# A change to a kernel

A Trainium2 kernel in raw Bass. Each change is traced through the code before it is run; then its result is given, and at the end why.

## The inputs

The reference program's inputs, by name, type and shape:

~~~text
L0_attn_x: float32 [4, 1024, 128]
L0_attn_qkv_w: float32 [384, 128]
L0_attn_proj_w: float32 [128, 128]
L0_attn_proj_b: float32 [128]
L0_attn_slopes: float32 [16]
L0_ffn_gate: float32 [8, 128]
L0_ffn_corr_bias: float32 [8]
L0_ffn_w1: float32 [8, 64, 64]
L0_ffn_w2: float32 [8, 64, 64]
L0_ffn_fc1_w: float32 [64, 128]
L0_ffn_fc2_w: float32 [128, 64]
L0_ffn_up_w: float32 [512, 128]
L0_ffn_down_w: float32 [128, 512]
~~~

## The kernel

This version passes the check below. Parts that the changes do not touch are left out, as marked.

~~~python
from contextlib import ExitStack
import numpy as np
import concourse.bass as bass
from concourse import mybir
F32 = mybir.dt.float32
F32R = mybir.dt.float32r
BF16 = mybir.dt.bfloat16
ALU = mybir.AluOpType
ACT = mybir.ActivationFunctionType
AX = mybir.AxisListType
P = 128
BATCH, SEQ, DIM = 4, 1024, 128
HEADS = 16
HD = DIM // HEADS
# ... lines 15 to 21 left out
CHUNK = 512
TILES = CHUNK // P
CHUNKS = BATCH * SEQ // CHUNK
HALVES = SEQ // CHUNK
GH = 4
HG = HEADS // GH
NGRP = BATCH * HG
KT = SEQ // P
PARTS = 3
# ... lines 31 to 33 left out
QK_ROWS = PARTS * PARTS * HD
SHIFT_ROW = QK_ROWS
PLAIN_K = SHIFT_ROW + PARTS
BIAS_ROW = 96
BIAS_ROWS = PARTS + KT * PARTS + PARTS
# ... lines 39 to 43 left out
UNITS = KT * GH
ROUTE_STEPS = 15
QKV_COL = P
ROT_COL = QKV_COL + 3 * DIM
IN_COL = ROT_COL + 2 * DIM
W_COLS = IN_COL + HIDDEN
class Chunk:
    def __init__(self, pair, k):
# ... lines 52 to 55 left out
        self.seen = self.batch + 1
        self.loads_ahead = not (isinstance(self.n, int) and self.n + 2 >= CHUNKS)
        self.at_least = self.n if isinstance(pair, int) else 2 + k
# ... lines 59 to 66 left out
        body(Chunk(pair, 1), False)
    body(Chunk(BATCH - 1, 0), False)
    body(Chunk(BATCH - 1, 1), True)
    tail(Chunk(BATCH - 1, 1))
def shape_constants():
    c = {}
    inv = (1.0 / np.float32(10000.0) ** (np.arange(0, HD, 2, dtype=np.float32) / np.float32(HD))).astype(np.float32)
    ang = (np.arange(SEQ, dtype=np.float32)[None, :] * inv[:, None]).astype(np.float32)
    rows = np.arange(P) % HD % HALF
    cos, sin = np.cos(ang.astype(np.float64))[rows], np.sin(ang.astype(np.float64))[rows]
    c["rope"] = np.stack([cos * SCALE, sin * SCALE, cos, sin], 1).astype(np.float32)
    pos = np.arange(SEQ)
    block, r = pos // P, pos % P
    part = np.arange(BIAS_ROWS) % PARTS
    kside, qside = np.zeros((BIAS_ROWS, SEQ)), np.zeros((BIAS_ROWS, SEQ))
    kside[:PARTS], qside[:PARTS] = r, 1.0
    for j in range(KT):
        at = PARTS * (1 + j)
        kside[at:at + PARTS] = P * (block - j)
        qside[at:at + PARTS] = block == j
    kside[-PARTS:], qside[-PARTS:] = 1.0, -r
    c["biasrows"] = np.stack([qside, kside], 1).astype(np.float32)
    sel = np.zeros((BIAS_ROWS, 2, 4), np.float32)
    for row in range(BIAS_ROWS):
        last = row >= BIAS_ROWS - PARTS
        sel[row, 0, 3 if last else part[row]] = 1.0
        sel[row, 1, part[row] if last else 3] = 1.0
    c["biassel"] = sel.reshape(BIAS_ROWS, 8)
    key, query = np.arange(P)[:, None], np.arange(P)[None, :]
    c["diag"] = np.stack([np.minimum(key - query, 0), np.minimum(query - key, 0)], 1).astype(np.float32)
    tri = np.tril(np.ones((EXPERTS, EXPERTS), np.float32), -1)
    c["earlier"] = np.broadcast_to(tri.reshape(1, -1), (P, EXPERTS * EXPERTS)).copy()
    c["ident"] = np.eye(P, dtype=np.float32)
    c["headsum"] = (np.arange(P)[:, None] // HD == np.arange(HEADS)[None, :]).astype(np.float32)
    return c
def program(nc, io, consts, out):
    ctx = ExitStack()
    with ctx:
        def sb(name, shape, dt=F32):
            return ctx.enter_context(nc.sbuf_tensor(name, shape, dt))
        def sem(name):
            return ctx.enter_context(nc.semaphore(name))
        x1_dram = nc.dram_tensor("x1_scratch", [BATCH * SEQ, DIM], F32)
        part_dram = [nc.dram_tensor(f"{n}_parts", [PARTS, BATCH * DIM, SEQ], BF16) for n in "qk"]
        shift_dram = nc.dram_tensor("shift_parts", [PARTS, BATCH * HEADS, SEQ], BF16)
        v_dram = nc.dram_tensor("v_scratch", [NGRP, P, KT, GH * VW], F32)
        o_dram = nc.dram_tensor("o_scratch", [BATCH * HEADS, VW, SEQ], F32)
        x_tiles = io["L0_attn_x"].rearrange("b (h t p) c -> (b h) p t c", p=P, t=TILES)
        x1_tiles = x1_dram[:, :].rearrange("(n t p) c -> n p t c", p=P, t=TILES)
        out_tiles = out.rearrange("b (h t p) c -> (b h) p t c", p=P, t=TILES)
        part_chunk = [d[:, :].rearrange("a (b c) (h t) -> b h c a t", b=BATCH, h=HALVES) for d in part_dram]
        part_group = [d[:, :].rearrange("a (g j d) t -> g a d j t", j=GH, d=HD) for d in part_dram]
        shift_group = shift_dram[:, :, :].rearrange("a (g j) t -> g a j t", j=GH)
        shift_heads = shift_dram[:, :, :].rearrange("a (b h) t -> a h b t", b=BATCH)
        shift_rows = shift_dram[:, :, :].rearrange("a (g j) (q r) -> g (j q) a r", j=GH, r=P)
        v_chunk = v_dram[:, :, :, :].rearrange("(b g) p (h k) c -> b h p g (k c)", b=BATCH, h=HALVES)
        v_group = v_dram[:, :, :, :]
        o_group = o_dram[:, :, :].rearrange("(g j) r t -> g j r t", j=GH)
        rden_dram = nc.dram_tensor("rden_scratch", [BATCH * HEADS, SEQ], F32)
        den_batch = o_dram[:, :, :].rearrange("(b j) r (e t) -> b j e r t", b=BATCH, t=P)[:, :, :, HD, :]
        rden_batch = rden_dram[:, :].rearrange("(b j) (e t) -> b j e t", b=BATCH, t=P)
        rden_chunk = rden_dram[:, :].rearrange("(b j) (h t) -> b h j t", b=BATCH, h=HALVES)
        o_chunk = o_dram[:, :, :].rearrange("(b j) r (h t) -> b h j r t", b=BATCH, h=HALVES)
        ident = sb("ident", [P, P])
        earlier = sb("earlier", [P, EXPERTS, EXPERTS])
        corr = sb("corr", [P, EXPERTS])
        proj_bias = sb("proj_bias", [P, DIM])
        w_hi = sb("w_hi", [P, W_COLS], F32R)
        w_lo = sb("w_lo", [P, W_COLS], F32R)
        w_out = sb("w_out", [P, HT, DIM])
        proj_t = sb("proj_t", [P, DIM])
        headsum = sb("headsum", [P, HEADS], BF16)
        norm_max = sb("norm_max", [HEADS, 2, CHUNKS])
        bound_ok = sb("bound_ok", [1, 1], mybir.dt.int32)
        head_scale = sb("head_scale", [P, BATCH * HEADS, 3])
        diag = sb("diag", [P, 2, P])
        bias_rows = sb("bias_rows", [P, 2, SEQ], BF16)
        bias_sel = sb("bias_sel", [P, 8])
        x_ln = sb("x_ln", [P, 2, TILES, DIM])
        rope = sb("rope", [P, 4, SEQ])
        q_op = [sb(f"q_op{i}", [P, GH, SEQ], BF16) for i in range(2)]
        k_op = [sb(f"k_op{i}", [P, GH, SEQ], BF16) for i in range(2)]
        ones = sb("ones", [HEADS, SEQ], BF16)
        x_in = sb("x_in", [P, 2, TILES, DIM])
        o_in = sb("o_in", [P, 2, CHUNK])
        rden = sb("rden", [P, 2, CHUNK])
        den_all = sb("den_all", [P, BATCH, P])
        den_rec = sb("den_rec", [P, BATCH, P])
        ln_loaded, rope_loaded = [sem("ln_loaded0"), sem("ln_loaded1")], sem("rope_loaded")
# ... lines 156 to 162 stand in the diff
            def tmp(name, shape, dt=F32):
                return own.enter_context(nc.sbuf_tensor(name, shape, dt))
            raw_up = tmp("raw_up", [P, ST, DIM])
            raw_w1 = tmp("raw_w1", [P, 4, LATENT])
            raw_w2 = tmp("raw_w2", [LATENT, EXPERTS, INTER])
            raw_fc1 = tmp("raw_fc1", [LATENT, DIM])
            raw_fc2 = tmp("raw_fc2", [P, LATENT])
            raw_down = tmp("raw_down", [P, SHARED])
            raw_gate = tmp("raw_gate", [EXPERTS, DIM])
            raw_qkv = tmp("raw_qkv", [P, 3, DIM])
            raw_proj = tmp("raw_proj", [P, DIM])
            w_all = tmp("w_all", [P, W_COLS])
            w1_t = tmp("w1_t", [LATENT, EXPERTS * INTER])
            fc2_t = tmp("fc2_t", [LATENT, DIM])
            headsum_f32 = tmp("headsum_f32", [P, HEADS])
            bias_f32 = tmp("bias_f32", [P, 2, SEQ])
            slope8 = tmp("slope8", [P, BATCH * HEADS])
            part_hi = tmp("part_hi", [P, BATCH * HEADS], BF16)
            part_mid = tmp("part_mid", [P, BATCH * HEADS], BF16)
            part_low = tmp("part_low", [P, BATCH * HEADS], BF16)
            rest1 = tmp("rest1", [P, BATCH * HEADS])
            rest2 = tmp("rest2", [P, BATCH * HEADS])
            bank = [own.enter_context(nc.psum_tensor(f"prep{i}", [P, CHUNK], F32)) for i in range(8)]
            prep_mm, prep_cp, prep_v = sem("prep_mm"), sem("prep_cp"), sem("prep_v")
            shared_in, w_whole, hi_ready = sem("shared_in"), sem("w_whole"), sem("hi_ready")
            known = IN_COL + SHARED
            gate_cols, qkv_cols, rot_cols = w_all[:, 0:P], w_all[:, QKV_COL:ROT_COL], w_all[:, ROT_COL:IN_COL]
            slopes = io["L0_attn_slopes"].rearrange("(a h) -> a h", a=1)
            br = slice(BIAS_ROW, FULL_K)
            fold_loads = [
                (ident[:, :], consts["ident"]),
                (raw_w1[:, :, :], io["L0_ffn_w1"].rearrange("(t e) i l -> (e i) t l", e=2)),
                (raw_w2[:, :, :], io["L0_ffn_w2"].rearrange("e l i -> l e i")),
                (raw_fc1[:, :], io["L0_ffn_fc1_w"]),
                (raw_fc2[:, :], io["L0_ffn_fc2_w"]),
            ]
            loads = [
                (raw_up[:, :, :], io["L0_ffn_up_w"].rearrange("(t p) c -> p t c", p=P)),
                (raw_down[:, :], io["L0_ffn_down_w"]),
                (raw_gate[:, :], io["L0_ffn_gate"]),
                (raw_qkv[:, :, :], io["L0_attn_qkv_w"].rearrange("(s p) c -> p s c", p=P)),
                (raw_proj[:, :], io["L0_attn_proj_w"]),
            ]
            table_loads = [
                (earlier[:, :, :], consts["earlier"].rearrange("p (a b) -> p a b", a=EXPERTS)),
                (corr[:, :], io["L0_ffn_corr_bias"].rearrange("(a h) -> a h", a=1).broadcast_to([P, EXPERTS])),
                (proj_bias[:, :], io["L0_attn_proj_b"].rearrange("(a h) -> a h", a=1).broadcast_to([P, DIM])),
                (slope8[:, :].rearrange("p (b h) -> p b h", b=BATCH), slopes.unsqueeze(1).broadcast_to([P, BATCH, HEADS])),
                (diag[:, :, :], consts["diag"]),
                (headsum_f32[:, :], consts["headsum"]),
                (bias_f32[br, :, :], consts["biasrows"]),
                (bias_sel[br, :], consts["biassel"]),
            ]
            @block.sync
            def _(sp):
                for dst, src in fold_loads:
                    sp.dma_start(dst, src).then_inc(f_loaded, 16)
                for dst, src in loads:
                    sp.dma_start(dst, src).then_inc(c_loaded, 16)
                for dst, src in table_loads:
                    sp.dma_start(dst, src).then_inc(t_loaded, 16)
                for n in range(2):
                    sp.dma_start(x_ln[:, n], x_tiles[n]).then_inc(ln_loaded[n], 16)
                sp.dma_start(rope[:, :, :], consts["rope"]).then_inc(rope_loaded, 16)
            @block.gpsimd
            def _(pool):
                for i in range(2):
                    nc.gpsimd.memset(q_op[i][64:BIAS_ROW], 0.0)
                    nc.gpsimd.memset(k_op[i][64:BIAS_ROW], 1.0)
                nc.gpsimd.memset(ones[:, :], 1.0)
            @block.scalar
            def _(act):
                act.wait_ge(prep_mm, 2)
                def copy(dst, src):
                    return nc.scalar.activation(dst, src, ACT.Copy)
                copy(w_all[:, IN_COL:known], bank[0][:, :]).then_inc(shared_in, 1)
                copy(w_out[:, 0:ST, :], bank[2][:, :].rearrange("p (t n) -> p t n", n=DIM))
                copy(proj_t[:, :], bank[7][:, 0:P])
                act.wait_ge(shared_in, 1)
                act.wait_ge(w_whole, 1)
# ... lines 243 to 269 left out
            def _(dve):
# ... lines 271 to 314 left out
                v.tensor_copy(w_out[:, ST:HT, :], bank[6][:, :].rearrange("p (t n) -> p t n", n=DIM))
# ... lines 316 to 321 left out
        token_pass(nc, sem, 1, locals())
        bound_shift(nc, sem, locals())
        exact_maxima(nc, sem, locals())
        attention(nc, sem, locals())
        token_pass(nc, sem, 2, locals())
def token_pass(nc, sem, number, env):
# ... lines 328 to 333 left out
    with ExitStack() as own:
        def sb(name, shape, dt=F32):
            return own.enter_context(nc.sbuf_tensor(f"p{number}_{name}", shape, dt))
        def ps(name, shape):
            return own.enter_context(nc.psum_tensor(f"p{number}_{name}", shape, F32))
        def s(name):
            return sem(f"p{number}_{name}")
        x = sb("x", [P, 2, TILES, DIM])
# ... lines 342 to 347 left out
        xn = sb("xn", [P, TILES, DIM])
        xn_t = sb("xn_t", [P, 2, 2, CHUNK], F32R)
        logit_t = sb("logit_t", [P, CHUNK])
# ... lines 351 to 367 left out
        relu = sb("relu", [P, HT, CHUNK])
        squared = sb("squared", [P, RT, CHUNK])
        hid = sb("hid", [P, HT, CHUNK])
        res = sb("res", [P, TILES, DIM])
        ps_t = ps("ps_t", [P, CHUNK])
        ps_g = ps("ps_g", [P, CHUNK])
        ps_h = ps("ps_h", [P, 2, CHUNK])
        ps_c = ps("ps_c", [P, CHUNK])
        ps_o = ps("ps_o", [P, TILES, DIM])
        ps_q = ps("ps_q", [P, 2, CHUNK])
# ... lines 378 to 388 left out
        if first:
            xn2 = sb("xn2", [P, TILES, DIM])
            xn2_t = sb("xn2_t", [P, 2, CHUNK], F32R)
            x_ln, ln_loaded, rope, rope_loaded = env["x_ln"], env["ln_loaded"], env["rope"], env["rope_loaded"]
            turn_a = sb("turn_a", [P, 2, CHUNK])
            turn_b = sb("turn_b", [P, 2, CHUNK])
            roped = sb("roped", [P, 2, CHUNK])
            left = sb("left", [P, 2, CHUNK])
            squares = sb("squares", [P, 2, CHUNK], BF16)
            parts = sb("parts", [P, 2, PARTS, CHUNK], BF16)
            v_ext = sb("v_ext", [P, HG, TILES, GH * VW])
# ... lines 400 to 406 left out
        else:
            x_in, o_in, rden, in_loaded = env["x_in"], env["o_in"], env["rden"], env["in_loaded"]
            x_biased = sb("x_biased", [P, TILES, DIM])
            o_norm = sb("o_norm", [P, CHUNK])
# ... lines 411 to 414 left out
        def _(sp):
            def load(c):
                if first:
                    sp.dma_start(x_ln[:, c.half], env["x_tiles"][c.n]).then_inc(ln_loaded[c.half], 16)
# ... lines 419 to 459 left out
        def _(pe):
# ... lines 461 to 528 left out
            def qkv(c):
                pe.wait_ge(xt2_ready, c.n + 1)
                for i, col in enumerate((QKV_COL, ROT_COL, QKV_COL + DIM, ROT_COL + DIM)):
# ... lines 532 to 537 left out
                for t in range(TILES):
                    col = QKV_COL + 2 * DIM
                    for i, (part, w) in enumerate(((0, w_hi), (1, w_hi), (0, w_lo))):
                        last = nc.tensor.matmul(ps_q[:, 0, t * P:(t + 1) * P], xn2_t[:, part, t * P:(t + 1) * P],
                                                w[:, col:col + DIM], start=(i == 0), stop=(i == 2))
                last.then_inc(v_made, 1)
            def norms(c):
# ... lines 545 to 547 left out
                for side in range(2):
                    last = nc.tensor.matmul(ps_q[0:HEADS, side, :], headsum[:, :], squares[:, side, :],
# ... lines 550 to 591 left out
        def _(act):
# ... lines 593 to 679 left out
            def tail(c):
                if first:
                    fill_bias_rows(on_scalar(nc), env, env["head_scale"], (env["q_op"][0], env["k_op"][0]))
# ... lines 683 to 742 left out
        def _(dve):
            v = nc.vector
            def moments(src, which, step, n):
# ... lines 746 to 758 left out
                v.tensor_scalar(var_in[:, which, :], var_n[:, which, :], 1.0 / DIM, EPS, ALU.mult,
# ... lines 760 to 768 left out
            def normalise_o(c):
                dve.wait_ge(in_loaded[c.half], 48 * c.seen)
# ... lines 771 to 773 left out
                v.tensor_tensor(o_norm[:, :], o_in[:, c.half, :], rden[:, c.half, :], ALU.mult).then_inc(o_ready, 1)
                v.tensor_tensor(x_biased[:, :, :], x_in[:, c.half],
                                proj_bias[:, :].unsqueeze(1).broadcast_to([P, TILES, DIM]),
                                ALU.add).then_inc(merged, 1)
            def merge(c):
# ... lines 779 to 782 left out
                v.tensor_tensor(x[:, c.half], x_biased[:, :, :], ps_q[:, 0, :].rearrange("p (t c) -> p t c", c=DIM),
# ... lines 784 to 796 left out
            def norm_source(c):
                return x_ln[:, c.half] if first else x[:, c.half]
            def norm_moments(c):
                if first:
                    dve.wait_ge(ln_loaded[c.half], 16 * c.seen)
# ... lines 802 to 877 left out
            def residual(c):
                dve.wait_ge(ffn_made, c.n + 1)
                if first:
                    dve.wait_ge(x_loaded[c.half], 16 * c.seen)
# ... lines 882 to 888 left out
            def rotary_products(c):
                at = slice(c.half * CHUNK, (c.half + 1) * CHUNK)
                for side in range(2):
                    if side == 1 and c.at_least >= 1:
                        dve.wait_ge(k_sum, c.n)
                    for i, dst in enumerate((turn_a, turn_b)):
                        dve.wait_ge(qk_made, 4 * c.n + 2 * side + i + 1)
                        v.tensor_tensor(dst[:, side, :], ps_q[:, i, :], rope[:, 2 * side + i, at],
# ... lines 897 to 913 left out
            def largest_norms(c):
                dve.wait_ge(norms_made, c.n + 1)
                v.tensor_reduce(env["norm_max"][:, :, bass.ds(c.n, 1)].rearrange("h s c -> h (s c)"), ps_q[0:HEADS, :, :],
# ... lines 917 to 942 left out
                for m in range(RT):
                    scale(c, m)
                    if first and c.at_least >= 1:
                        for t in ((0, 1), (2,), (3,), ())[m]:
                            norm2(c.next(-1), t)
                    if m == 1 and not end:
                        take_low(c.next())
                if first and c.loads_ahead:
                    norm_moments(c.next(2))
                if first and c.at_least >= 1:
                    take_low2(c.next(-1))
                    rotary_products(c.next(-1))
                if not first and c.loads_ahead:
                    normalise_o(c.next(2))
                if not end:
                    route(c.next())
                if first and c.loads_ahead:
                    norm_centre(c.next(2))
                if first and c.at_least >= 1:
                    rotary_q(c.next(-1))
                residual(c)
            def tail(c):
                if first:
                    largest_norms(c.next(-1))
                    for t in range(TILES):
                        norm2(c, t)
                    take_low2(c)
                    rotary_products(c)
                    rotary_q(c)
                    largest_norms(c)
            in_chunks(dve, lead, body, tail)
def load_merge(sp, env, c):
    half, loaded = c.half, env["in_loaded"][c.half]
    sp.dma_start(env["x_in"][:, half], env["x1_tiles"][c.n]).then_inc(loaded, 16)
    sp.dma_start(env["o_in"][:, half], env["o_chunk"][c.batch, half][:, 0:HD, :]).then_inc(loaded, 16)
    sp.dma_start(env["rden"][:, half], env["rden_chunk"][c.batch, half].unsqueeze(1)
                 .broadcast_to([HEADS, HD, CHUNK])).then_inc(loaded, 16)
def load_sums(sp, env, batch):
    sp.dma_start(env["den_all"][:, batch], env["den_batch"][batch]).then_inc(env["den_loaded"], 16)
def reciprocals(nc, dve, env, batch):
    dve.wait_ge(env["den_loaded"], 16 * max(batch + 1, BATCH - 1))
    nc.vector.reciprocal(env["den_rec"][:, batch], env["den_all"][:, batch]).then_inc(env["den_turned"], 1)
def store_reciprocals(sp, env, batch):
    sp.wait_ge(env["den_turned"], batch + 1)
    sp.dma_start(env["rden_batch"][batch], env["den_rec"][:, batch]).then_inc(env["den_stored"], 16)
def load_parts(sp, env, group, q_op, k_op, loaded):
    for a in range(PARTS):
        for b in range(PARTS):
            at = HD * (PARTS * a + b)
            sp.dma_start(q_op[at:at + HD], env["part_group"][0][group, b]).then_inc(loaded, 16)
            sp.dma_start(k_op[at:at + HD], env["part_group"][1][group, a]).then_inc(loaded, 16)
PART_LOADS = 2 * PARTS * PARTS
def on_vector(nc):
    return lambda out, in_, factor: nc.vector.tensor_scalar(out, in_, factor, None, ALU.mult)
def on_scalar(nc):
    return lambda out, in_, factor: nc.scalar.activation(out, in_, ACT.Copy, scale=factor)
def fill_bias_row(multiply, env, now, ops, n):
    br = slice(BIAS_ROW, FULL_K)
    j, side = divmod(n, 2)
    return multiply(ops[side][br, j, :], env["bias_rows"][br, side, :], now[br, j, 1 + side:2 + side])
def fill_bias_rows(multiply, env, now, ops):
    for n in range(2 * GH):
        last = fill_bias_row(multiply, env, now, ops, n)
    return last
def pieces(limit):
    cuts = sorted({0, CHUNK, SEQ, limit})
    return [(lo, hi, hi <= limit) for lo, hi in zip(cuts, cuts[1:])]
def bound_shift(nc, sem, env):
    norm_max, bound_ok, ident = env["norm_max"], env["bound_ok"], env["ident"]
    ones = env["ones"]
    with ExitStack() as own:
        def sb(name, shape, dt=F32):
            return own.enter_context(nc.sbuf_tensor(f"bs_{name}", shape, dt))
        product = sb("product", [HEADS, BATCH])
        both = sb("both", [HEADS, 2, BATCH])
        bound = sb("bound", [HEADS, BATCH])
        half = sb("half", [HEADS, BATCH])
        within = sb("within", [HEADS, BATCH])
        all_within = sb("all_within", [HEADS, 1])
        minus = sb("minus", [HEADS, BATCH])
        left = sb("left", [HEADS, BATCH])
        hi, mid = sb("hi", [HEADS, BATCH], BF16), sb("mid", [HEADS, BATCH], BF16)
        part = sb("part", [HEADS, PARTS, BATCH])
        shift = sb("shift", [HEADS, PARTS, BATCH, SEQ], BF16)
        ps = own.enter_context(nc.psum_tensor("bs_ps", [P, CHUNK], F32))
        step, rooted, turned = sem("bs_step"), sem("bs_rooted"), sem("bs_turned")
        half_set, ready, judged = sem("bs_half_set"), sem("bs_ready"), sem("bs_judged")
        rows = [(a, b) for a in range(PARTS) for b in range(BATCH)]
        def widen(multiply, a, b):
            return multiply(shift[:, a, b, :], ones[:, :], part[:, a, b:b + 1])
        block = own.enter_context(nc.Block())
        @block.gpsimd
        def _(pool):
            nc.gpsimd.memset(half[:, :], 0.5).then_inc(half_set, 1)
            pool.wait_ge(half_set, 1)
            pool.wait_ge(step, 2)
            nc.gpsimd.tensor_tensor(bound[:, :], product[:, :], half[:, :], ALU.pow).then_inc(rooted, 1)
        @block.tensor
        def _(pe):
            pe.wait_ge(judged, 1)
            nc.tensor.transpose(ps[0:1, 0:HEADS], all_within[:, :], ident[0:HEADS, 0:HEADS]).then_inc(turned, 1)
        @block.vector
        def _(dve):
            v = nc.vector
            v.tensor_reduce(both[:, :, :], norm_max[:, :, :].rearrange("h s (b c) -> h s b c", c=HALVES),
                            AX.X, ALU.max).then_inc(step, 1)
            dve.wait_ge(step, 1)
            v.tensor_tensor(product[:, :], both[:, 0, :], both[:, 1, :], ALU.mult).then_inc(step, 1)
            dve.wait_ge(rooted, 1)
            v.tensor_scalar(within[:, :], bound[:, :], SHIFT_LIMIT, None, ALU.is_le).then_inc(step, 1)
            dve.wait_ge(step, 3)
            v.tensor_reduce(all_within[:, :], within[:, :], AX.X, ALU.min).then_inc(judged, 1)
            v.tensor_scalar(minus[:, :], bound[:, :], -1.0, None, ALU.mult).then_inc(step, 1)
            dve.wait_ge(step, 4)
            v.tensor_copy(hi[:, :], minus[:, :]).then_inc(step, 1)
            dve.wait_ge(step, 5)
            v.tensor_copy(part[:, 0, :], hi[:, :])
            v.tensor_tensor(left[:, :], minus[:, :], hi[:, :], ALU.subtract).then_inc(step, 1)
            dve.wait_ge(step, 6)
            v.tensor_copy(mid[:, :], left[:, :]).then_inc(step, 1)
            dve.wait_ge(step, 7)
            v.tensor_copy(part[:, 1, :], mid[:, :])
            v.tensor_tensor(part[:, 2, :], left[:, :], mid[:, :], ALU.subtract).then_inc(step, 1)
            dve.wait_ge(step, 8)
            for a, b in rows[3:]:
                last = widen(on_vector(nc), a, b)
            last.then_inc(ready, 1)
            dve.wait_ge(turned, 1)
            v.tensor_reduce(bound_ok[:, :], ps[0:1, 0:HEADS], AX.X, ALU.min).then_inc(step, 1)
        @block.scalar
        def _(act):
            act.wait_ge(step, 8)
            for a, b in rows[:3]:
                last = widen(on_scalar(nc), a, b)
            last.then_inc(ready, 1)
        @block.sync
        def _(sp):
# ... lines 1080 to 1085 stand in the diff
    with ExitStack() as own:
        def sb(name, shape, dt=F32):
            return own.enter_context(nc.sbuf_tensor(f"mx_{name}", shape, dt))
        def s(name):
            return sem(f"mx_{name}")
        q_op, k_op = env["q_op"][1], env["k_op"][1]
        now = sb("now", [P, 2, GH, 3])
        largest = sb("largest", [P, UNITS])
        largest_t = sb("largest_t", [UNITS, P])
        rest = sb("rest", [UNITS, P])
        shift = sb("shift", [UNITS, PARTS, P], BF16)
        scores = own.enter_context(nc.psum_tensor("mx_scores", [P, 2, SEQ], F32))
        ps_t = own.enter_context(nc.psum_tensor("mx_ps_t", [P, CHUNK], F32))
# ... lines 1099 to 1104 stand in the diff
            with sp.If(sp.value_load(bound_ok[0:1, 0:1], min_val=0, max_val=1) == 0):
                sp.wait_ge(env["shift_stored"], 16 * PARTS)
                load_parts(sp, env, 0, q_op, k_op, loaded)
                with sp.Fori(0, NGRP - 1) as g:
                    sp.wait_ge(scores_made, UNITS * (g + 1))
                    load_parts(sp, env, g + 1, q_op, k_op, loaded)
                    sp.wait_ge(shift_ready, g + 1)
                    sp.dma_start(env["shift_rows"][g], shift[:, :, :]).then_inc(shift_stored, 16)
# ... lines 1113 to 1118 stand in the diff
                with pe.Fori(0, NGRP) as g:
                    pe.wait_ge(loaded, 16 * PART_LOADS * (g + 1))
                    pe.wait_ge(bias_set, g + 1)
                    for j in range(GH):
                        for qt in range(KT):
                            u = KT * j + qt
                            pe.wait_ge(reduced, UNITS * g + u + 1)
                            for lo, hi, behind in pieces(qt * P):
                                rows = FULL_K if behind else PLAIN_K
                                last = nc.tensor.matmul(scores[:, u % 2, lo:hi], q_op[0:rows, j, qt * P:(qt + 1) * P],
                                                        k_op[0:rows, j, lo:hi], start=True, stop=True)
                            last.then_inc(scores_made, 1)
                    pe.wait_ge(reduced, UNITS * (g + 1) + 2)
                    nc.tensor.transpose(ps_t[0:UNITS, 0:P], largest[:, :], ident[:, :]).then_inc(turned, 1)
        @block.vector
        def _(dve):
            with dve.If(dve.value_load(bound_ok[0:1, 0:1], min_val=0, max_val=1) == 0):
                v = nc.vector
                v.memset(largest[:, :], 0.0).then_inc(reduced, 2)
                def fill(g, par):
                    v.tensor_copy(now[:, par], head_scale[:, bass.ds(GH * g, GH), :]).then_inc(now_set, 1)
                    dve.wait_ge(now_set, g + 1)
                    fill_bias_rows(on_vector(nc), env, now[:, par], (q_op, k_op)).then_inc(bias_set, 1)
                def group(g, par, end):
                    for j in range(GH):
                        for qt in range(KT):
                            u = KT * j + qt
                            dve.wait_ge(scores_made, UNITS * g + u + 1)
                            block_at = scores[:, u % 2, qt * P:(qt + 1) * P]
                            v.scalar_tensor_tensor(out=block_at, in0=diag[:, 1, :],
                                                   scalar=now[:, par, j, 0:1], in1=block_at,
                                                   op0=ALU.mult, op1=ALU.add).then_inc(diag_added, 1)
                            dve.wait_ge(diag_added, UNITS * g + u + 1)
                            v.tensor_reduce(largest[:, u:u + 1], scores[:, u % 2, :], AX.X, ALU.max).then_inc(reduced, 1)
                    if not end:
                        fill(g + 1, 1 - par)
                    dve.wait_ge(turned, g + 1)
                    v.tensor_scalar(largest_t[:, :], ps_t[0:UNITS, 0:P], -1.0, None, ALU.mult).then_inc(part_step, 1)
                    dve.wait_ge(part_step, 4 * g + 1)
                    if not isinstance(g, int) or g >= 1:
                        dve.wait_ge(shift_stored, 16 * g)
                    v.tensor_copy(shift[:, 0, :], largest_t[:, :]).then_inc(part_step, 1)
                    dve.wait_ge(part_step, 4 * g + 2)
                    v.tensor_tensor(rest[:, :], largest_t[:, :], shift[:, 0, :], ALU.subtract).then_inc(part_step, 1)
                    dve.wait_ge(part_step, 4 * g + 3)
                    v.tensor_copy(shift[:, 1, :], rest[:, :]).then_inc(part_step, 1)
                    dve.wait_ge(part_step, 4 * g + 4)
                    v.tensor_tensor(shift[:, 2, :], rest[:, :], shift[:, 1, :], ALU.subtract).then_inc(shift_ready, 1)
                fill(0, 0)
                group(0, 0, False)
                with dve.Fori(0, NGRP // 2 - 1) as pair:
                    group(2 * pair + 1, 1, False)
                    group(2 * pair + 2, 0, False)
                group(NGRP - 1, 1, True)
def attention(nc, sem, env):
    diag, head_scale = env["diag"], env["head_scale"]
    with ExitStack() as own:
        def sb(name, shape, dt=F32):
            return own.enter_context(nc.sbuf_tensor(f"at_{name}", shape, dt))
        def s(name):
            return sem(f"at_{name}")
        q_op, k_op = env["q_op"], env["k_op"]
        now = sb("now", [P, 2, GH, 3])
        v_op = [sb(f"v_op{i}", [P, KT, GH * VW]) for i in range(2)]
        weights = sb("weights", [P, PSTEPS, GH, SEQ])
        o_out = sb("o_out", [P, SEQ])
        start = sb("start", [1, 3])
        scores = own.enter_context(nc.psum_tensor("at_scores", [P, SLOTS, SEQ], F32))
        acc = own.enter_context(nc.psum_tensor("at_acc", [P, SEQ], F32))
        qk_loaded, v_loaded = env["qk_loaded"], [s("v_loaded0"), s("v_loaded1")]
        now_set, bias_set = s("now_set"), s("bias_set")
        scores_made, diag_added = s("scores_made"), s("diag_added")
        slots_free = s("slots_free")
        steps_free = s("steps_free")
        o_ready, o_stored = s("o_ready"), s("o_stored")
        block = own.enter_context(nc.Block())
        def in_groups(eng, body):
            body(0, 0, 0, False)
            with eng.Fori(0, NGRP // 2 - 1) as pair:
                body(2 * pair + 1, 1, pair, False)
                body(2 * pair + 2, 0, pair + 1, False)
# ... lines 1200 to 1218 stand in the diff
            with sp.Fori(0, NGRP // 2 - 1) as pair:
                for par in range(2):
                    g = 2 * pair + par
                    sp.wait_ge(scores_made, UNITS * (g + 1))
                    load(g + 2, par)
                    sp.wait_ge(steps_free, KT * (g + 1) + PSTEPS)
                    load_v(g + 2, par)
                    store(g)
            for b in range(BATCH - 1):
                load_sums(sp, env, b)
            store(NGRP - 2)
            for b in range(BATCH - 1):
                store_reciprocals(sp, env, b)
            sp.wait_ge(env["den_stored"], 16 * (BATCH - 1))
            load_merge(sp, env, Chunk(0, 0))
            load_merge(sp, env, Chunk(0, 1))
            store(NGRP - 1)
            sp.wait_ge(o_stored, 16 * GH * NGRP + 1)
        @block.gpsimd
        def _(pool):
            nc.gpsimd.memset(start[:, 0:1], 0.0).then_inc(slots_free, SLOTS)
            nc.gpsimd.memset(start[:, 1:2], 0.0).then_inc(steps_free, PSTEPS)
            nc.gpsimd.memset(start[:, 2:3], 0.0).then_inc(o_stored, 1)
        @block.tensor
        def _(pe):
# ... lines 1244 to 1250 stand in the diff
                pe.wait_ge(slots_free, UNITS * g + before)
                for lo, hi, ahead in pieces((kt + 1) * P):
                    rows = PLAIN_K if ahead else FULL_K
                    last = nc.tensor.matmul(scores[:, u % SLOTS, lo:hi], k_op[par][0:rows, j, kt * P:(kt + 1) * P],
                                            q_op[par][0:rows, j, lo:hi], start=True, stop=True)
                last.then_inc(scores_made, 1)
            def weigh(g, par, seen, kt, half):
                if half == 0:
                    pe.wait_ge(slots_free, SLOTS + UNITS * g + GH * (kt + 1))
                    if kt == 0:
                        pe.wait_ge(v_loaded[par], 16 * (seen + 1))
                if kt == 0:
                    pe.wait_ge(o_ready, 2 * g + 1 + half)
                cols = slice(half * CHUNK, (half + 1) * CHUNK)
                for j in range(GH):
                    last = nc.tensor.matmul(acc[32 * j:32 * j + VW, cols], v_op[par][:, kt, VW * j:VW * (j + 1)],
                                            weights[:, kt % PSTEPS, j, cols], start=(kt == 0), stop=(kt == KT - 1))
                if half == 1:
                    last.then_inc(steps_free, 1)
            def body(g, par, seen, end):
                def ahead(kt, j):
                    if kt < KT:
                        score(g, par, seen, GH * kt + j)
                    elif not end:
                        score(g + 1, 1 - par, seen + par, GH * (kt - KT) + j)
                for kt in range(KT):
                    ahead(kt + 1, 2)
                    weigh(g, par, seen, kt, 0)
                    ahead(kt + 1, 3)
                    ahead(kt + 2, 0)
                    weigh(g, par, seen, kt, 1)
                    ahead(kt + 2, 1)
            for u in range(GH + 2):
                score(0, 0, 0, u)
            in_groups(pe, body)
        @block.vector
        def _(dve):
            v = nc.vector
            def take_scales(g, par):
                v.tensor_copy(now[:, par], head_scale[:, bass.ds(GH * g, GH), :]).then_inc(now_set, 1)
            def read_acc(g, half):
                if half == 0:
                    dve.wait_ge(steps_free, KT * (g + 1) + PSTEPS)
                    dve.wait_ge(o_stored, 16 * GH * g + 1)
                cols = slice(half * CHUNK, (half + 1) * CHUNK)
                v.tensor_copy(o_out[:, cols], acc[:, cols]).then_inc(o_ready, 1)
            def body(g, par, seen, end):
                for u in range(UNITS):
                    kt, j = divmod(u, GH)
                    if u in (GH + 1, GH + 2) and (not isinstance(g, int) or g > 0):
                        read_acc(g - 1, u - GH - 1)
                    dve.wait_ge(scores_made, UNITS * g + u + 1)
                    block_at = scores[:, u % SLOTS, kt * P:(kt + 1) * P]
                    v.scalar_tensor_tensor(out=block_at, in0=diag[:, 0, :], scalar=now[:, par, j, 0:1],
                                           in1=block_at, op0=ALU.mult, op1=ALU.add).then_inc(diag_added, 1)
                    if u == FILL_FROM - 1 and not end:
                        take_scales(g + 1, 1 - par)
                    if end and u % FILL_FROM == FILL_FROM - 1 and u // FILL_FROM < BATCH - 1:
                        reciprocals(nc, dve, env, u // FILL_FROM)
                    n = (u - FILL_FROM) // 2
                    if u >= FILL_FROM and u % 2 == 0 and n < 2 * GH and not end:
                        if n == 0:
                            dve.wait_ge(now_set, g + 2)
                        row = fill_bias_row(on_vector(nc), env, now[:, 1 - par], (q_op[1 - par], k_op[1 - par]), n)
                        if n == 2 * GH - 1:
                            row.then_inc(bias_set, 1)
            v.memset(acc[:, :], 0.0).then_inc(o_ready, 2)
            take_scales(0, 0)
            dve.wait_ge(now_set, 1)
            in_groups(dve, body)
            read_acc(NGRP - 1, 0)
            read_acc(NGRP - 1, 1)
        @block.scalar
        def _(act):
            with act.Fori(0, NGRP) as g:
                for u in range(UNITS):
                    kt, j = divmod(u, GH)
                    if j == 0:
                        act.wait_ge(steps_free, KT * g + kt + 1)
                    act.wait_ge(diag_added, UNITS * g + u + 1)
# ... lines 1331 to 1335 left out
def kernel(**inputs):
# ... lines 1337 to 1347 left out
    out = nc.dram_tensor("out_0_dram", (BATCH, SEQ, DIM), F32, kind="ExternalOutput").ap()
# ... lines 1349 to 1351 left out
~~~

## The check

Each version is built for the chip and then run in the instruction-level simulator with its race detector on. The run must end, and the outputs must be finite and agree with the reference within bounds. A version can fail by a data race, a semaphore race, a deadlock, NaN or inf, wrong values, a read of memory that it has not written, or a refusal by the build. The simulator fills memory that was never written with NaN and refuses most reads of bytes that still belong to an earlier tile.

## Change 1, to the kernel above

~~~diff
--- before.py
+++ after.py
@@ -156,7 +156,7 @@
         qk_loaded = [sem("qk_loaded0"), sem("qk_loaded1")]
         in_loaded = [sem("in_loaded0"), sem("in_loaded1")]
         den_loaded, den_turned, den_stored = sem("den_loaded"), sem("den_turned"), sem("den_stored")
-        shift_stored = sem("shift_stored")
+        shift_stored, first_shift = sem("shift_stored"), sem("first_shift")
         w_ready = sem("w_ready")
         f_loaded, c_loaded, t_loaded = sem("f_loaded"), sem("c_loaded"), sem("t_loaded")
         with nc.Block() as block, ExitStack() as own:
@@ -1080,6 +1080,9 @@
             load_parts(sp, env, 0, env["q_op"][0], env["k_op"][0], env["qk_loaded"][0])
             sp.wait_ge(ready, 2)
             for a in range(PARTS):
+                row = env["q_op"][0][SHIFT_ROW + a:SHIFT_ROW + a + 1]
+                sp.dma_start(row, shift[0:GH, a, 0, :]).then_inc(env["first_shift"], 16)
+            for a in range(PARTS):
                 sp.dma_start(env["shift_heads"][a], shift[:, a]).then_inc(env["shift_stored"], 16)
 def exact_maxima(nc, sem, env):
     ident, diag, head_scale, bound_ok = env["ident"], env["diag"], env["head_scale"], env["bound_ok"]
@@ -1099,6 +1102,7 @@
         loaded, now_set, bias_set = s("loaded"), s("now_set"), s("bias_set")
         scores_made, diag_added, reduced = s("scores_made"), s("diag_added"), s("reduced")
         turned, part_step, shift_ready, shift_stored = s("turned"), s("part_step"), s("shift_ready"), s("shift_stored")
+        replaced = s("replaced")
         block = own.enter_context(nc.Block())
         @block.sync
         def _(sp):
@@ -1113,6 +1117,9 @@
                 sp.wait_ge(shift_ready, NGRP)
                 sp.dma_start(env["shift_rows"][NGRP - 1], shift[:, :, :]).then_inc(shift_stored, 16)
                 sp.wait_ge(shift_stored, 16 * NGRP)
+                sp.wait_ge(env["first_shift"], 16 * PARTS)
+                sp.dma_start(env["q_op"][0][SHIFT_ROW:PLAIN_K], env["shift_group"][0]).then_inc(replaced, 16)
+                sp.wait_ge(replaced, 16)
         @block.tensor
         def _(pe):
             with pe.If(pe.value_load(bound_ok[0:1, 0:1], min_val=0, max_val=1) == 0):
@@ -1200,19 +1207,17 @@
             body(NGRP - 1, 1, NGRP // 2 - 1, True)
         @block.sync
         def _(sp):
-            def load_shift(g, par):
-                sp.dma_start(q_op[par][SHIFT_ROW:PLAIN_K], env["shift_group"][g]).then_inc(qk_loaded[par], 16)
             def load(g, par):
                 load_parts(sp, env, g, q_op[par], k_op[par], qk_loaded[par])
-                load_shift(g, par)
+                sp.dma_start(q_op[par][SHIFT_ROW:PLAIN_K], env["shift_group"][g]).then_inc(qk_loaded[par], 16)
             def load_v(g, par):
                 sp.dma_start(v_op[par][:, :, :], env["v_group"][g]).then_inc(v_loaded[par], 16)
             def store(g):
                 sp.wait_ge(o_ready, 2 * g + 4)
                 for j in range(GH):
                     sp.dma_start(env["o_group"][g, j], o_out[32 * j:32 * j + VW, :]).then_inc(o_stored, 16)
+            sp.wait_ge(env["first_shift"], 16 * PARTS)
             sp.wait_ge(env["shift_stored"], 16 * PARTS)
-            load_shift(0, 0)
             load_v(0, 0)
             load(1, 1)
             load_v(1, 1)
@@ -1244,7 +1249,11 @@
             def score(g, par, seen, u):
                 kt, j = divmod(u, GH)
                 if u == 0:
-                    pe.wait_ge(qk_loaded[par], 16 * (PART_LOADS + 1) * (seen + 1))
+                    if isinstance(g, int) and g == 0:
+                        pe.wait_ge(qk_loaded[0], 16 * PART_LOADS)
+                        pe.wait_ge(env["first_shift"], 16 * PARTS)
+                    else:
+                        pe.wait_ge(qk_loaded[par], 16 * ((PART_LOADS + 1) * (seen + 1) - (1 - par)))
                     if not (isinstance(g, int) and g == 0):
                         pe.wait_ge(bias_set, g)
                 before = {0: 2, 1: 3, 2: 1}.get(u, u + 1)
~~~

### Trace

1. Hunks in order, with no judgement.
 - Hunk 1: a new semaphore `first_shift` beside `shift_stored`.
 - Hunk 2: at the end of `bound_shift`, three DMAs copy `shift[0:GH, a, 0, :]` into `q_op[0]` rows 72, 73 and 74, each +16 on `first_shift`, ahead of the three stores to `shift_heads`.
 - Hunk 3: a new semaphore `replaced`.
 - Hunk 4: in the `bound_ok == 0` branch, a wait on `first_shift` 48, a DMA of `shift_group[0]` into `q_op[0]` rows 72:75, and a wait on `replaced`.
 - Hunk 5: in `attention`, `load_shift(0, 0)` goes and a wait on `first_shift` 48 comes; `load` carries its shift DMA inline.
 - Hunk 6: the `score` waits are recounted for `qk_loaded`.

2. Names. `first_shift` is assigned in `program` before the `locals()` calls that feed `bound_shift`, `exact_maxima` and `attention`. `q_op` and `shift_group` are there as well. In `exact_maxima` the local `q_op` is `env["q_op"][1]`, but the new DMA spells `env["q_op"][0]`, so it does not hit the wrong buffer. There the bare `shift_stored` is the local `mx_` semaphore, and the wait of 16 * NGRP is on that one.

3. Shape and content of the new copy. HD = 128/16 = 8, QK_ROWS = 72, SHIFT_ROW = 72, PLAIN_K = 75. The destination `q_op[0][72+a:73+a]` is [1, 4, 1024] BF16 and the source is [4, 1024] BF16: 4096 elements each, no cast. Does the differing rank matter? `load_merge` already copies a [16, 8, 512] source into `rden[:, half]` of [128, 512], so ranks may differ at equal counts. The element order is head, then position, on both sides. Source partitions come from dim 0 (four rows), and the destination stays in one partition, so no later dim steps partitions.

4. Are these the right values? `shift_dram` head index is `(b h)`, and `shift_group` splits it `(g j)`. Group 0 is therefore batch 0, heads 0 to 3, which is `shift[0:4, a, 0, :]`. The removed load of `shift_group[0]` gave row 72+a, head j, the same numbers.

5. Is the source complete when read? `sp.wait_ge(ready, 2)` stands above the new loop, with one increment from Vector after its nine rows and one from Scalar after its three. Batch 0, part 0 is Scalar's; parts 1 and 2 are Vector's. Both precede the copy.

6. Who else touches rows 72:75 of `q_op[0]`? Pool memsets rows 64:96 in the preparation block, which closes earlier. `load_parts` writes rows 0:72 and `fill_bias_rows` starts at row 96. No concurrent writer overlaps.

7. Fallback branch. Both writers of rows 72:75 could collide: the provisional copy and the replacement. `sp.wait_ge(env["first_shift"], 16 * PARTS)` sits before the second, and `sp.wait_ge(replaced, 16)` after it. The replacement reads DRAM group 0, last written by `shift_rows[0]`; the wait `shift_stored, 16 * NGRP` covers that. The branch ends with the rows replaced before SP leaves the block, ahead of the PE's reads in `attention`. Without the branch the provisional rows stay, as intended.

8. `qk_loaded` counts. Parity 0: `bound_shift` posts 18 loads, 288; group 0 waits 16 * 18 = 288. Group 2 adds 19 loads, total 592; its wait is 16 * (19*2 - 1) = 592. A middle group 8 has seen 4: loads 18 + 4*19 = 94, wait 19*5 - 1 = 94. Last even group 14: seen 7, 18 + 133 = 151 and 152 - 1 = 151. Parity 1: group 1 waits 19 * 16 = 304 and gets 19 loads; group 15, seen 7, waits 152 against 8*19 = 152. All match the whole total, so no partial sum of two loads can satisfy them: the load of g+2 is issued after `scores_made` for group g. Group 0's shift rows have their own wait, `first_shift` 48, which is likewise the full count.

9. Can the loop expression be built? `seen` may be a loop value; subtracting an int from one already happens in `read_acc(g - 1, ...)`. The `isinstance` test selects the first arm only for the literal 0 passed by `score(0, 0, 0, u)`. The `bias_set` wait remains within `u == 0` and is still skipped for group 0.

10. Lifetime of `bs_shift`. It is freed when `bound_shift` returns while three additional DMAs may still read it. In `attention`, SP waits for both `first_shift` and `shift_stored` before `load_v(0, 0)` writes the reused space. Scalar's `weights` writes follow scores, and the PE waited on `first_shift` before the first one. The early unwaited writers (`now`, Pool's `start`) could touch only bytes that the old stores also read until `shift_stored`, so the new reads, a subset of those bytes, add no new overlap.

11. The same question in the fallback. `largest_t` and the later `mx_` tensors may lie over `bs_shift`. Vector writes `largest_t` after the PE's scores, which need loads issued after SP's wait on the global `shift_stored` 48, yet not on `first_shift`. Does the order hold? The new DMAs have outermost size 4, so by the Trainium skill's DMA page they use the lowest four engines. The stores have outermost size 16 and use all sixteen, behind them on the same queue. That page says the semaphore increment is strongly ordered after every earlier write of its engine, so 48 on `shift_stored` implies that the first copies are finished. A detector that ignores this could complain, but only when the branch is taken and the addresses overlap. A small residue remains.

12. Deadlock check. `first_shift` reaches 48 with no dependence on later work; its waiters are SP and PE. `replaced` gets its 16 from the DMA directly before it. No cycle appears.

13. Forecast. The counts, contents and rewritten rows are consistent. The riskiest new access is the direct copy into `q_op[0]` rows 72:75, which `pe.wait_ge(env["first_shift"], 16 * PARTS)` closes for the PE and SP's wait closes for the replacement. The remaining doubt is step 11's indirect ordering in the fallback, a possible data race. A pass is expected.

Verdict before the run: it passes the check (chance of passing: 85 in 100).

### Result

The version failed with a data race.

~~~text
RaceCondition: Single-core race (core 0)
WRITE(at_weights) without proper synchronization with prior op READ(bs_shift) that updates shift_stored to 16, but this WRITE only waited on shift_stored >= 0. The prior op is SDMA packets on HWDGE queue of SP (qSPDynamicHW) engines 0,1,2,3,4,5,6,7,8,9,10,11,12,13,14,15 (#112 on engine 0).
Prior Instruction I-3030 :  SP DMACopy out=[dt.bfloat16@shift_parts_set:[[1024, 16], [16384, 4], [1, 1024]]] in=[dt.bfloat16@bs_shift_set:[[12288, 16], [1024, 4], [1, 1024]]] queue=qSPDynamicHW mode=Copy oob_is_err=True cce_op=AluOpType.bypass single_packet=False ant_dge_precooked=True  update:S[shift_stored]+=16
Current Instruction I-5871 : ACT Activation wait:S[at_diag_added]>=R[Activation_tmp_5868] out=[dt.float32@at_weights_set:[[16384, 128], [1, 1024]]] in=[dt.float32@at_scores_set:[[3072, 128], [1, 1024]], 0, 1, 0] func=ActivationFunctionType.Exp  update:S[at_slots_free]++1
~~~

## Trying a fix

The message pairs a Scalar write of `at_weights` with the earlier DMA from `bs_shift` to `shift_parts`, which adds 16 to `shift_stored`; the write is known to follow only a count of 0. Before the change, `score(0, 0, 0, 0)` waited for 19 loads on `qk_loaded[0]`, and the nineteenth, `load_shift(0, 0)`, was issued after SP's wait for `shift_stored` 48. Scores, `diag_added` and `weights` inherited that order. The new first arm asks for 18 loads and `first_shift` 48, all possible while the three stores still read. Step 10 covered only the copies' reads here. A repair can put `shift_stored` 48 before Scalar's first `weights` write. A wait on Scalar does that and leaves the first scores free of the stores; `v_op` writes already follow SP's wait.

~~~diff
--- before.py
+++ after.py
@@ -1332,4 +1332,5 @@
         @block.scalar
         def _(act):
+            act.wait_ge(env["shift_stored"], 16 * PARTS)
             with act.Fori(0, NGRP) as g:
                 for u in range(UNITS):
~~~

Three stores bring `shift_stored` to exactly 48, so Scalar writes no `weights` before their reads end, and no store depends on Scalar, so no deadlock arises. `first_shift` still reaches Scalar through PE and Vector. The second half of `at_now` is also written after early scores, but `now` is only 96 bytes and likely lies before `bs_shift`. Step 11's fallback ordering remains a small risk. A pass is likely. Chance of passing: 88 in 100.

The patched version passed the check.

The run confirms that Scalar's wait for `shift_stored` 48 closes the reported race; the patched version was not run on a chip. It cures the fault and gives up the overlap with the stores of the first `weights` writes and of what follows them. The fourth score already waits for `slots_free` 4, which needs Scalar's first activation, so only the first three scores stay free of the stores. The forecast's "no store depends on Scalar" is too wide: the stores wait for `ready` 2, which needs Scalar's three rows in `bound_shift`. None depends on Scalar's work in `attention`, so no cycle arises.

## Why change 1 failed

The rule comes from the Trainium skill's DMA page: only a DMA's full semaphore count means that all its data has landed, and DMAs from one issuing engine do not complete in FIFO order. The count of the three copies on `first_shift` therefore shows nothing about the three stores issued behind them. The protection had been the place of `load_shift(0, 0)` behind SP's wait.

On a chip nothing orders the pair either, so softmax weights could be stored as shifts for later groups. How often is not run.

The trace in hindsight. Step 10 went wrong: "Scalar's `weights` writes follow scores, and the PE waited on `first_shift` before the first one." It raised the right overlap but took `first_shift` as covering every reader of `bs_shift`. The same step's "add no new overlap" looked for new reads, while the change had removed an order for old ones. Step 1 noted that `load_shift(0, 0)` goes, and step 4 compared only its data; no step listed what its place after SP's wait had ordered. Step 13 carried the error on when it named step 11's ordering as the remaining doubt.

Step 8's counts recount correctly (288, 592, 94, 151), but they show only that operands arrived. Step 12 stands.

Step 11 doubted another pair, the new copies against `mx_` tensors in the fallback. The message does not report it, and the patched version leaves it as it was. Within one ring a later packet's write comes after an earlier packet's read, so the argument through `shift_stored` holds as long as the stores use every engine that the copies use.

To carry over. When a removed DMA was issued behind a wait and its semaphore gated another engine, list every buffer release that this chain ordered, and check that each writer of the reused bytes is still ordered, directly or through other engines, after every outstanding DMA read of those bytes.
